# A change to a kernel

A Trainium2 kernel in Tile for eight cores. Each change is traced through the code before it is run; then its result is given, and at the end why.

## The inputs

From the reference program:

~~~python
kernel_name = 'mk_adj_resnorm_d2_adj_r2_c1d30c'
~~~

The reference program's inputs, by name, type and shape, before any split over the cores:

~~~text
x: bfloat16 [64, 128, 256]
adj: bfloat16 [64, 128, 128]
nodemask: bfloat16 [64, 128]
L0_gnn_Wqk: bfloat16 [256, 512]
L0_gnn_Wv: bfloat16 [256, 256]
L1_gnn_Wq_w: bfloat16 [256, 256]
L1_gnn_Wq_b: bfloat16 [256]
L1_gnn_Wk_w: bfloat16 [256, 256]
L1_gnn_Wk_b: bfloat16 [256]
L1_gnn_Wv_w: bfloat16 [256, 256]
L1_gnn_Wv_b: bfloat16 [256]
~~~

## The kernel

This version passes the check below.

~~~python
import concourse.bass as bass
import concourse.tile as tile
from concourse import mybir
from concourse.libnrt import (
    PhysicalAddress,
    get_dma_mask_from_physical,
    logical_to_physical_core_id,
)
from concourse.masks import make_identity
BF = mybir.dt.bfloat16
F32 = mybir.dt.float32
ACT = mybir.ActivationFunctionType
ALU = mybir.AluOpType
AX = mybir.AxisListType
ET = mybir.EngineType
NG = 8
N = 128
D = 256
GS = 2
NQ = NG // GS
EPS = 1e-5
CORES = ("core_a", "core_b", "hbm")
def input_shard_spec():
    return {
        "x": (CORES, None, None),
        "adj": (CORES, None, None),
        "nodemask": (CORES, None),
    }
def kernel(tc: tile.TileContext, ins: dict, outs: list) -> None:
    nc = tc.nc
    x, adj, nodemask = ins["x"], ins["adj"], ins["nodemask"]
    out = outs[0]
    with (
        tc.sbuf_pool(name="const", bufs=1) as cp,
        tc.sbuf_pool(name="work", bufs=2) as wp,
        tc.psum_pool(name="ps", bufs=1) as pp,
    ):
        land = cp.tile([N, 7, NG, D], BF, name="land")
        fin = cp.tile([N, NG, D], BF, name="fin")
        x_sb = [cp.tile([N, GS, D], BF, name=f"x{q}") for q in range(NQ)]
        a_sb = [cp.tile([N, GS, N], BF, name=f"a{q}") for q in range(NQ)]
        wqk = cp.tile([128, 2, 2 * D], BF, name="wqk")
        wv0 = cp.tile([128, 2, D], BF, name="wv0")
        wq1 = cp.tile([128, 2, D], BF, name="wq1")
        wk1 = cp.tile([128, 2, D], BF, name="wk1")
        wv1 = cp.tile([128, 2, D], BF, name="wv1")
        bqc = cp.tile([128, 2], BF, name="bqc")
        bvr = cp.tile([1, D], BF, name="bvr")
        msk = cp.tile([GS, NQ, N], BF, name="msk")
        xr = x.rearrange("g n d -> n g d")
        ar = adj.rearrange("g i j -> i g j")
        def wload(eng, t, name):
            eng.dma_start(out=t[:], in_=ins[name].rearrange("(b p) e -> p b e", p=128))
        wload(nc.sync, wqk, "L0_gnn_Wqk")
        nc.scalar.dma_start(out=x_sb[0][:], in_=xr[:, 0:GS, :])
        nc.sync.dma_start(out=a_sb[0][:], in_=ar[:, 0:GS, :])
        wload(nc.scalar, wv0, "L0_gnn_Wv")
        nc.gpsimd.dma_start(
            out=msk[:], in_=nodemask.rearrange("(q g) n -> g q n", g=GS)
        )
        nc.sync.dma_start(out=x_sb[1][:], in_=xr[:, GS : 2 * GS, :])
        nc.sync.dma_start(out=a_sb[1][:], in_=ar[:, GS : 2 * GS, :])
        wload(nc.sync, wq1, "L1_gnn_Wq_w")
        wload(nc.sync, wk1, "L1_gnn_Wk_w")
        wload(nc.sync, wv1, "L1_gnn_Wv_w")
        nc.gpsimd.dma_start(out=bqc[:], in_=ins["L1_gnn_Wq_b"].rearrange("(b p) -> p b", p=128))
        nc.gpsimd.dma_start(out=bvr[:], in_=ins["L1_gnn_Wv_b"].rearrange("(o d) -> o d", o=1))
        for q in range(2, NQ):
            nc.sync.dma_start(out=x_sb[q][:], in_=xr[:, q * GS : (q + 1) * GS, :])
            nc.sync.dma_start(out=a_sb[q][:], in_=ar[:, q * GS : (q + 1) * GS, :])
        epst = cp.tile([128, 1], F32, name="epst")
        nc.vector.memset(epst[:], EPS)
        warm = cp.tile([128, 1], F32, name="warm")
        nc.scalar.activation(out=warm[:], in_=epst[:], func=ACT.Ln)
        ident = cp.tile([128, 128], BF, name="ident")
        make_identity(nc, ident[:])
        onesr = cp.tile([1, D], BF, name="onesr")
        nc.vector.memset(onesr[:], 1.0)
        onesc = cp.tile([128, 1], BF, name="onesc")
        nc.vector.memset(onesc[:], 1.0)
        with tc.collective(
            replica_groups=[list(range(8))], shared_outs=[land[:]], sems=NQ
        ) as cc:
            mskn = cp.tile([GS, NQ, N], F32, name="mskn")
            nc.vector.tensor_scalar(
                out=mskn[:], in0=msk[:], scalar1=-1.0 / 16.0, scalar2=None, op0=ALU.mult
            )
            sel = cp.tile([128, NQ, GS * (GS + 1)], BF, name="sel")
            nc.vector.memset(sel[:], 0.0)
            mk_ps = pp.tile([128, NQ, GS], BF, name="mk_ps", tag="sm")
            for q in range(NQ):
                nc.tensor.transpose(mk_ps[:, q, :], msk[:, q, :], ident[0:GS, 0:GS])
            nc.vector.tensor_copy(
                out=sel[:].rearrange("p q (g k) -> p q g k", k=GS + 1)[:, :, :, 0],
                in_=mk_ps[:],
            )
            qkT_ps = pp.tile([128, 2, 2, D], BF, name="qkT_ps", tag="tr", bufs=2)
            for h in range(2):
                for ab in range(2):
                    for db in range(2):
                        nc.tensor.transpose(
                            qkT_ps[:, h, ab, db * 128 : (db + 1) * 128],
                            wqk[:, db, h * D + ab * 128 : h * D + (ab + 1) * 128],
                            ident[:],
                        )
            qkT = cp.tile([128, 2, 2, D], BF, name="qkT")
            nc.vector.tensor_copy(out=qkT[:], in_=qkT_ps[:])
            m_ps = pp.tile([128, 2, D], F32, name="m_ps", tag="tz")
            for db in range(2):
                for ab in range(2):
                    nc.tensor.matmul(
                        m_ps[:, db, :],
                        lhsT=qkT[:, 0, ab, db * 128 : (db + 1) * 128],
                        rhs=qkT[:, 1, ab, :],
                        start=ab == 0,
                        stop=ab == 1,
                    )
            m_sb = cp.tile([128, 2, D], BF, name="m_sb")
            nc.scalar.copy(out=m_sb[:], in_=m_ps[:])
            a1 = cp.tile([128, 2, D], BF, name="a1")
            wv1T = cp.tile([128, 2, D], BF, name="wv1T")
            crow = cp.tile([1, D], BF, name="crow")
            def prep_l1():
                a_ps = pp.tile([128, 2, D], F32, name="a_ps", tag="tz")
                for db in range(2):
                    for ob in range(2):
                        nc.tensor.matmul(
                            a_ps[:, db, :],
                            lhsT=wq1[:, ob, db * 128 : (db + 1) * 128],
                            rhs=wk1[:, ob, :],
                            start=ob == 0,
                            stop=ob == 1,
                        )
                nc.scalar.copy(out=a1[:], in_=a_ps[:])
                c_ps = pp.tile([1, D], F32, name="c_ps", tag="sm")
                for ob in range(2):
                    nc.tensor.matmul(
                        c_ps[:],
                        lhsT=bqc[:, ob : ob + 1],
                        rhs=wk1[:, ob, :],
                        start=ob == 0,
                        stop=ob == 1,
                    )
                nc.scalar.copy(out=crow[:], in_=c_ps[:])
                vT_ps = pp.tile([128, 2, D], BF, name="vT_ps", tag="tr", bufs=2)
                for ob in range(2):
                    for db in range(2):
                        nc.tensor.transpose(
                            vT_ps[:, db, ob * 128 : (ob + 1) * 128],
                            wv1[:, ob, db * 128 : (db + 1) * 128],
                            ident[:],
                        )
                nc.vector.tensor_copy(out=wv1T[:], in_=vT_ps[:])
            W = GS * N
            x1s, aTs = {}, {}
            def norm_stats(y, tagp):
                st = wp.tile([128, GS, 6], F32, name="st", tag="st" + tagp)
                mv = wp.tile([128, GS, 2], F32, name="mv", tag="mv" + tagp)
                rs = wp.tile([128, GS], F32, name="rs", tag="rsd" + tagp)
                for g in range(GS):
                    nc.vector.bn_stats(out=st[:, g, :], in_=y[:, g, :])
                    nc.vector.bn_aggr(out=mv[:, g, :], in_=st[:, g, :])
                ln = wp.tile([128, GS], F32, name="ln", tag="ln" + tagp)
                nc.scalar.activation(out=ln[:], in_=mv[:, :, 1], func=ACT.Ln, bias=epst[:])
                nc.scalar.activation(out=rs[:], in_=ln[:], func=ACT.Exp, scale=-0.5)
                return mv, rs
            def layer0(q):
                xs, as_ = x_sb[q], a_sb[q]
                tr = pp.tile([128, 3, W], BF, name="tr", tag="tr", bufs=2)
                for g in range(GS):
                    for db in range(2):
                        nc.tensor.transpose(
                            tr[:, db, g * N : (g + 1) * N],
                            xs[:, g, db * 128 : (db + 1) * 128],
                            ident[:],
                        )
                    nc.tensor.transpose(
                        tr[:, 2, g * N : (g + 1) * N], as_[:, g, :], ident[:]
                    )
                xaT = wp.tile([128, 3, W], BF, name="xaT", tag="xaT", bufs=3)
                nc.vector.tensor_copy(out=xaT[:], in_=tr[:])
                aTs[q] = xaT
                t_ps = pp.tile([128, 2, W], F32, name="t_ps", tag="tz")
                for eb in range(2):
                    for db in range(2):
                        nc.tensor.matmul(
                            t_ps[:, eb, :],
                            lhsT=m_sb[:, db, eb * 128 : (eb + 1) * 128],
                            rhs=xaT[:, db, :],
                            start=db == 0,
                            stop=db == 1,
                        )
                t_sb = wp.tile([128, 2, W], BF, name="t_sb")
                nc.scalar.copy(out=t_sb[:], in_=t_ps[:])
                r_ps = pp.tile([128, W], F32, name="r_ps", tag="rs")
                v_ps = pp.tile([128, GS, D], F32, name="v_ps", tag="v", bufs=3)
                for g in range(GS):
                    for db in range(2):
                        nc.tensor.matmul(
                            v_ps[:, g, :],
                            lhsT=xaT[:, db, g * N : (g + 1) * N],
                            rhs=wv0[:, db, :],
                            start=db == 0,
                            stop=db == 1,
                        )
                for g in range(GS):
                    for eb in range(2):
                        nc.tensor.matmul(
                            r_ps[:, g * N : (g + 1) * N],
                            lhsT=xaT[:, eb, g * N : (g + 1) * N],
                            rhs=t_sb[:, eb, g * N : (g + 1) * N],
                            start=eb == 0,
                            stop=eb == 1,
                        )
                ra = wp.tile([128, W], BF, name="ra")
                nc.vector.tensor_tensor(out=ra[:], in0=r_ps[:], in1=xaT[:, 2, :], op=ALU.mult)
                w_ps = pp.tile([GS, N], F32, name="w_ps", tag="sm")
                for g in range(GS):
                    nc.tensor.matmul(
                        w_ps[:],
                        lhsT=sel[:, q, g * GS : (g + 1) * GS],
                        rhs=ra[:, g * N : (g + 1) * N],
                        start=g == 0,
                        stop=g == GS - 1,
                    )
                nw = wp.tile([GS, N], F32, name="nw")
                nc.vector.tensor_tensor(out=nw[:], in0=w_ps[:], in1=mskn[:, q, :], op=ALU.mult)
                nmx = wp.tile([GS, 1], F32, name="nmx")
                nc.vector.tensor_reduce(out=nmx[:], in_=nw[:], axis=AX.X, op=ALU.min)
                ex = wp.tile([GS, N], F32, name="ex")
                es = wp.tile([GS, 1], F32, name="es")
                nc.scalar.activation(
                    out=ex[:], in_=nw[:], func=ACT.Exp, bias=nmx[:], scale=-1.0, accum_out=es[:]
                )
                er = wp.tile([GS, 1], F32, name="er")
                nc.vector.reciprocal(out=er[:], in_=es[:])
                exn = wp.tile([GS, N], BF, name="exn")
                nc.vector.tensor_scalar(
                    out=exn[:], in0=ex[:], scalar1=er[:], scalar2=None, op0=ALU.mult
                )
                p_ps = pp.tile([128, GS], BF, name="p_ps", tag="sm")
                nc.tensor.transpose(p_ps[:], exn[:], ident[0:GS, 0:GS])
                p_sb = wp.tile([128, GS], F32, name="p_sb")
                nc.vector.tensor_copy(out=p_sb[:], in_=p_ps[:])
                y = wp.tile([128, GS, D], BF, name="y")
                for g in range(GS):
                    nc.vector.scalar_tensor_tensor(
                        out=y[:, g, :], in0=v_ps[:, g, :], scalar=p_sb[:, g : g + 1],
                        in1=xs[:, g, :], op0=ALU.mult, op1=ALU.add,
                    )
                mv, rs = norm_stats(y, "0")
                x1 = wp.tile([128, GS, D], BF, name="x1", tag="x1", bufs=3)
                for g in range(GS):
                    nc.vector.tensor_scalar(
                        out=x1[:, g, :], in0=y[:, g, :], scalar1=mv[:, g, 0:1],
                        scalar2=rs[:, g : g + 1], op0=ALU.subtract, op1=ALU.mult,
                    )
                x1s[q] = x1
            def layer1(q):
                x1, aT = x1s[q], aTs[q]
                tr = pp.tile([128, 2, W], BF, name="tr1", tag="tr", bufs=2)
                for g in range(GS):
                    for db in range(2):
                        nc.tensor.transpose(
                            tr[:, db, g * N : (g + 1) * N],
                            x1[:, g, db * 128 : (db + 1) * 128],
                            ident[:],
                        )
                xT = wp.tile([128, 2, W], BF, name="xT1")
                nc.vector.tensor_copy(out=xT[:], in_=tr[:])
                z_ps = pp.tile([128, 2, W], F32, name="z_ps", tag="tz")
                for eb in range(2):
                    nc.tensor.matmul(
                        z_ps[:, eb, :], lhsT=crow[:, eb * 128 : (eb + 1) * 128],
                        rhs=onesr[:, 0:W], start=True, stop=False,
                    )
                    for db in range(2):
                        nc.tensor.matmul(
                            z_ps[:, eb, :],
                            lhsT=a1[:, db, eb * 128 : (eb + 1) * 128],
                            rhs=xT[:, db, :],
                            start=False,
                            stop=db == 1,
                        )
                z_sb = wp.tile([128, 2, W], BF, name="z_sb")
                nc.scalar.copy(out=z_sb[:], in_=z_ps[:])
                v_ps = pp.tile([128, GS, D], F32, name="v1_ps", tag="v", bufs=3)
                for g in range(GS):
                    nc.tensor.matmul(
                        v_ps[:, g, :], lhsT=onesr[:, 0:N], rhs=bvr[:], start=True, stop=False
                    )
                    for db in range(2):
                        nc.tensor.matmul(
                            v_ps[:, g, :],
                            lhsT=xT[:, db, g * N : (g + 1) * N],
                            rhs=wv1T[:, db, :],
                            start=False,
                            stop=db == 1,
                        )
                v1 = wp.tile([128, GS, D], BF, name="v1")
                nc.scalar.copy(out=v1[:], in_=v_ps[:])
                s_ps = pp.tile([128, W], F32, name="s_ps", tag="rs")
                for g in range(GS):
                    for eb in range(2):
                        nc.tensor.matmul(
                            s_ps[:, g * N : (g + 1) * N],
                            lhsT=xT[:, eb, g * N : (g + 1) * N],
                            rhs=z_sb[:, eb, g * N : (g + 1) * N],
                            start=eb == 0,
                            stop=eb == 1,
                        )
                e1 = wp.tile([128, W], BF, name="e1")
                nc.scalar.activation(out=e1[:], in_=s_ps[:], func=ACT.Exp)
                ea = wp.tile([128, W], BF, name="ea")
                nc.vector.tensor_tensor(out=ea[:], in0=e1[:], in1=aT[:, 2, :], op=ALU.mult)
                o_ps = pp.tile([128, GS, D], F32, name="o_ps", tag="v", bufs=3)
                n_ps = pp.tile([128, GS], F32, name="n_ps", tag="sm")
                for g in range(GS):
                    lt = ea[:, g * N : (g + 1) * N]
                    nc.tensor.matmul(n_ps[:, g : g + 1], lhsT=lt, rhs=onesc[:], start=True, stop=True)
                    nc.tensor.matmul(o_ps[:, g, :], lhsT=lt, rhs=v1[:, g, :], start=True, stop=True)
                rn = wp.tile([128, GS], F32, name="rn")
                nc.vector.reciprocal(out=rn[:], in_=n_ps[:])
                y = wp.tile([128, GS, D], BF, name="y2")
                for g in range(GS):
                    nc.vector.scalar_tensor_tensor(
                        out=y[:, g, :], in0=o_ps[:, g, :], scalar=rn[:, g : g + 1],
                        in1=x1[:, g, :], op0=ALU.mult, op1=ALU.add,
                    )
                mv, rs = norm_stats(y, "1")
                for g in range(GS):
                    nc.vector.tensor_scalar(
                        out=fin[:, q * GS + g, :], in0=y[:, g, :], scalar1=mv[:, g, 0:1],
                        scalar2=rs[:, g : g + 1], op0=ALU.subtract, op1=ALU.mult,
                    )
            prep_l1()
            layer0(0)
            for q in range(1, NQ):
                layer0(q)
                layer1(q - 1)
            layer1(NQ - 1)
            for arm in tc.SwitchCoreId([ET.Pool, ET.SP]):
                lg = arm.logical
                rank = lg % 8
                if rank:
                    node = arm.node_id_4
                    dst = PhysicalAddress.from_phys(
                        logical_to_physical_core_id(lg - rank, node & 1, trn_type="TRN2"),
                        node_id=node,
                    )
                    mask = get_dma_mask_from_physical(arm.pa.phys, dst.phys)
                    for q in range(NQ):
                        cc.remote_dma(
                            land[:, rank - 1, q * GS : (q + 1) * GS, :],
                            fin[:, q * GS : (q + 1) * GS, :],
                            remote_sem=cc.sems[q],
                            pid=dst.pnc,
                            routing_id=dst.rid,
                            dma_engine_mask=mask,
                        )
                else:
                    node = arm.node_id_4
                    tot = 0
                    cc.wait_entry_barrier(synchronizes=[land[:]])
                    for r in range(1, 8):
                        ps = logical_to_physical_core_id(lg + r, node & 1, trn_type="TRN2")
                        tot += bin(get_dma_mask_from_physical(ps, arm.pa.phys)).count("1")
                    outv = out.rearrange("(r g) n d -> n r g d", g=NG)
                    for q in range(NQ):
                        gsl = slice(q * GS, (q + 1) * GS)
                        nc.sync.dma_start(out=outv[:, 0, gsl, :], in_=fin[:, gsl, :])
                        cc.wait_inc(cc.sems[q], tot, acquire=[land[:, :, gsl, :]])
                        for g in range(q * GS, (q + 1) * GS):
                            nc.sync.dma_start(out=outv[:, 1:8, g, :], in_=land[:, :, g, :])
~~~

## The check

Each version is built for the chip and then run in the instruction-level simulator with its race detector on. The run must end, and the outputs must be finite and agree with the reference within bounds. A version can fail by a data race, a semaphore race, a deadlock, NaN or inf, wrong values, a read of memory that it has not written, or a refusal by the build. The simulator fills memory that was never written with NaN and refuses most reads of bytes that still belong to an earlier tile. Tile gives a tile its slot at its first write; tiles of one tag take their slots in the order in which the code first writes them, while other ready work may be reordered; a deadlock over slots is found when the kernel is built.

## Change 1, to the kernel above

~~~diff
--- before.py
+++ after.py
@@ -45,7 +45,8 @@
         wk1 = cp.tile([128, 2, D], BF, name="wk1")
         wv1 = cp.tile([128, 2, D], BF, name="wv1")
         bqc = cp.tile([128, 2], BF, name="bqc")
-        bvr = cp.tile([1, D], BF, name="bvr")
+        bvp = cp.tile([128, D], BF, name="bvp")
+        nc.gpsimd.memset(bvp[:], 0.0)
         msk = cp.tile([GS, NQ, N], BF, name="msk")
         xr = x.rearrange("g n d -> n g d")
         ar = adj.rearrange("g i j -> i g j")
@@ -64,17 +65,16 @@
         wload(nc.sync, wk1, "L1_gnn_Wk_w")
         wload(nc.sync, wv1, "L1_gnn_Wv_w")
         nc.gpsimd.dma_start(out=bqc[:], in_=ins["L1_gnn_Wq_b"].rearrange("(b p) -> p b", p=128))
-        nc.gpsimd.dma_start(out=bvr[:], in_=ins["L1_gnn_Wv_b"].rearrange("(o d) -> o d", o=1))
+        nc.gpsimd.dma_start(out=bvp[0:1, :], in_=ins["L1_gnn_Wv_b"].rearrange("(o d) -> o d", o=1))
         for q in range(2, NQ):
             nc.sync.dma_start(out=x_sb[q][:], in_=xr[:, q * GS : (q + 1) * GS, :])
             nc.sync.dma_start(out=a_sb[q][:], in_=ar[:, q * GS : (q + 1) * GS, :])
-        epst = cp.tile([128, 1], F32, name="epst")
-        nc.vector.memset(epst[:], EPS)
         warm = cp.tile([128, 1], F32, name="warm")
-        nc.scalar.activation(out=warm[:], in_=epst[:], func=ACT.Ln)
+        nc.vector.memset(warm[:], 0.0)
+        nc.scalar.activation(out=warm[:], in_=warm[:], func=ACT.Exp)
         ident = cp.tile([128, 128], BF, name="ident")
         make_identity(nc, ident[:])
-        onesr = cp.tile([1, D], BF, name="onesr")
+        onesr = cp.tile([128, N], BF, name="onesr")
         nc.vector.memset(onesr[:], 1.0)
         onesc = cp.tile([128, 1], BF, name="onesc")
         nc.vector.memset(onesc[:], 1.0)
@@ -94,34 +94,11 @@
                 out=sel[:].rearrange("p q (g k) -> p q g k", k=GS + 1)[:, :, :, 0],
                 in_=mk_ps[:],
             )
-            qkT_ps = pp.tile([128, 2, 2, D], BF, name="qkT_ps", tag="tr", bufs=2)
-            for h in range(2):
-                for ab in range(2):
-                    for db in range(2):
-                        nc.tensor.transpose(
-                            qkT_ps[:, h, ab, db * 128 : (db + 1) * 128],
-                            wqk[:, db, h * D + ab * 128 : h * D + (ab + 1) * 128],
-                            ident[:],
-                        )
-            qkT = cp.tile([128, 2, 2, D], BF, name="qkT")
-            nc.vector.tensor_copy(out=qkT[:], in_=qkT_ps[:])
-            m_ps = pp.tile([128, 2, D], F32, name="m_ps", tag="tz")
-            for db in range(2):
-                for ab in range(2):
-                    nc.tensor.matmul(
-                        m_ps[:, db, :],
-                        lhsT=qkT[:, 0, ab, db * 128 : (db + 1) * 128],
-                        rhs=qkT[:, 1, ab, :],
-                        start=ab == 0,
-                        stop=ab == 1,
-                    )
-            m_sb = cp.tile([128, 2, D], BF, name="m_sb")
-            nc.scalar.copy(out=m_sb[:], in_=m_ps[:])
             a1 = cp.tile([128, 2, D], BF, name="a1")
             wv1T = cp.tile([128, 2, D], BF, name="wv1T")
-            crow = cp.tile([1, D], BF, name="crow")
+            ccol = cp.tile([128, 2], F32, name="ccol")
             def prep_l1():
-                a_ps = pp.tile([128, 2, D], F32, name="a_ps", tag="tz")
+                a_ps = pp.tile([128, 2, D], F32, name="a_ps", tag="tz", bufs=2)
                 for db in range(2):
                     for ob in range(2):
                         nc.tensor.matmul(
@@ -132,16 +109,17 @@
                             stop=ob == 1,
                         )
                 nc.scalar.copy(out=a1[:], in_=a_ps[:])
-                c_ps = pp.tile([1, D], F32, name="c_ps", tag="sm")
-                for ob in range(2):
-                    nc.tensor.matmul(
-                        c_ps[:],
-                        lhsT=bqc[:, ob : ob + 1],
-                        rhs=wk1[:, ob, :],
-                        start=ob == 0,
-                        stop=ob == 1,
-                    )
-                nc.scalar.copy(out=crow[:], in_=c_ps[:])
+                c_ps = pp.tile([128, 2], F32, name="c_ps", tag="sm")
+                for eb in range(2):
+                    for ob in range(2):
+                        nc.tensor.matmul(
+                            c_ps[:, eb : eb + 1],
+                            lhsT=wk1[:, ob, eb * 128 : (eb + 1) * 128],
+                            rhs=bqc[:, ob : ob + 1],
+                            start=ob == 0,
+                            stop=ob == 1,
+                        )
+                nc.vector.tensor_copy(out=ccol[:], in_=c_ps[:])
                 vT_ps = pp.tile([128, 2, D], BF, name="vT_ps", tag="tr", bufs=2)
                 for ob in range(2):
                     for db in range(2):
@@ -160,9 +138,10 @@
                 for g in range(GS):
                     nc.vector.bn_stats(out=st[:, g, :], in_=y[:, g, :])
                     nc.vector.bn_aggr(out=mv[:, g, :], in_=st[:, g, :])
-                ln = wp.tile([128, GS], F32, name="ln", tag="ln" + tagp)
-                nc.scalar.activation(out=ln[:], in_=mv[:, :, 1], func=ACT.Ln, bias=epst[:])
-                nc.scalar.activation(out=rs[:], in_=ln[:], func=ACT.Exp, scale=-0.5)
+                nc.gpsimd.tensor_scalar(
+                    out=rs[:], in0=mv[:, :, 1], scalar1=EPS, scalar2=-0.5,
+                    op0=ALU.add, op1=ALU.pow,
+                )
                 return mv, rs
             def layer0(q):
                 xs, as_ = x_sb[q], a_sb[q]
@@ -180,35 +159,29 @@
                 xaT = wp.tile([128, 3, W], BF, name="xaT", tag="xaT", bufs=3)
                 nc.vector.tensor_copy(out=xaT[:], in_=tr[:])
                 aTs[q] = xaT
-                t_ps = pp.tile([128, 2, W], F32, name="t_ps", tag="tz")
-                for eb in range(2):
-                    for db in range(2):
-                        nc.tensor.matmul(
-                            t_ps[:, eb, :],
-                            lhsT=m_sb[:, db, eb * 128 : (eb + 1) * 128],
-                            rhs=xaT[:, db, :],
-                            start=db == 0,
-                            stop=db == 1,
-                        )
-                t_sb = wp.tile([128, 2, W], BF, name="t_sb")
-                nc.scalar.copy(out=t_sb[:], in_=t_ps[:])
+                qk = []
+                for h in range(2):
+                    t_ps = pp.tile([128, 2, W], F32, name="t_ps", tag="tz", bufs=2)
+                    for ab in range(2):
+                        for db in range(2):
+                            nc.tensor.matmul(
+                                t_ps[:, ab, :],
+                                lhsT=wqk[:, db, h * D + ab * 128 : h * D + (ab + 1) * 128],
+                                rhs=xaT[:, db, :],
+                                start=db == 0,
+                                stop=db == 1,
+                            )
+                    t_sb = wp.tile([128, 2, W], BF, name="t_sb", tag=f"t_sb{h}")
+                    nc.scalar.copy(out=t_sb[:], in_=t_ps[:])
+                    qk.append(t_sb)
+                qT, kT = qk
                 r_ps = pp.tile([128, W], F32, name="r_ps", tag="rs")
-                v_ps = pp.tile([128, GS, D], F32, name="v_ps", tag="v", bufs=3)
-                for g in range(GS):
-                    for db in range(2):
-                        nc.tensor.matmul(
-                            v_ps[:, g, :],
-                            lhsT=xaT[:, db, g * N : (g + 1) * N],
-                            rhs=wv0[:, db, :],
-                            start=db == 0,
-                            stop=db == 1,
-                        )
                 for g in range(GS):
                     for eb in range(2):
                         nc.tensor.matmul(
                             r_ps[:, g * N : (g + 1) * N],
-                            lhsT=xaT[:, eb, g * N : (g + 1) * N],
-                            rhs=t_sb[:, eb, g * N : (g + 1) * N],
+                            lhsT=kT[:, eb, g * N : (g + 1) * N],
+                            rhs=qT[:, eb, g * N : (g + 1) * N],
                             start=eb == 0,
                             stop=eb == 1,
                         )
@@ -223,6 +196,16 @@
                         start=g == 0,
                         stop=g == GS - 1,
                     )
+                v_ps = pp.tile([128, GS, D], F32, name="v_ps", tag="v", bufs=2)
+                for g in range(GS):
+                    for db in range(2):
+                        nc.tensor.matmul(
+                            v_ps[:, g, :],
+                            lhsT=xaT[:, db, g * N : (g + 1) * N],
+                            rhs=wv0[:, db, :],
+                            start=db == 0,
+                            stop=db == 1,
+                        )
                 nw = wp.tile([GS, N], F32, name="nw")
                 nc.vector.tensor_tensor(out=nw[:], in0=w_ps[:], in1=mskn[:, q, :], op=ALU.mult)
                 nmx = wp.tile([GS, 1], F32, name="nmx")
@@ -242,16 +225,17 @@
                 nc.tensor.transpose(p_ps[:], exn[:], ident[0:GS, 0:GS])
                 p_sb = wp.tile([128, GS], F32, name="p_sb")
                 nc.vector.tensor_copy(out=p_sb[:], in_=p_ps[:])
+                pv = wp.tile([128, GS, D], BF, name="pv")
+                for g in range(GS):
+                    nc.scalar.activation(
+                        out=pv[:, g, :], in_=v_ps[:, g, :], func=ACT.Copy, scale=p_sb[:, g : g + 1]
+                    )
                 y = wp.tile([128, GS, D], BF, name="y")
-                for g in range(GS):
-                    nc.vector.scalar_tensor_tensor(
-                        out=y[:, g, :], in0=v_ps[:, g, :], scalar=p_sb[:, g : g + 1],
-                        in1=xs[:, g, :], op0=ALU.mult, op1=ALU.add,
-                    )
+                nc.vector.tensor_tensor(out=y[:], in0=pv[:], in1=xs[:], op=ALU.add)
                 mv, rs = norm_stats(y, "0")
                 x1 = wp.tile([128, GS, D], BF, name="x1", tag="x1", bufs=3)
                 for g in range(GS):
-                    nc.vector.tensor_scalar(
+                    nc.gpsimd.tensor_scalar(
                         out=x1[:, g, :], in0=y[:, g, :], scalar1=mv[:, g, 0:1],
                         scalar2=rs[:, g : g + 1], op0=ALU.subtract, op1=ALU.mult,
                     )
@@ -268,26 +252,26 @@
                         )
                 xT = wp.tile([128, 2, W], BF, name="xT1")
                 nc.vector.tensor_copy(out=xT[:], in_=tr[:])
-                z_ps = pp.tile([128, 2, W], F32, name="z_ps", tag="tz")
+                z_ps = pp.tile([128, 2, W], F32, name="z_ps", tag="tz", bufs=2)
+                z_sb = wp.tile([128, 2, W], BF, name="z_sb")
                 for eb in range(2):
-                    nc.tensor.matmul(
-                        z_ps[:, eb, :], lhsT=crow[:, eb * 128 : (eb + 1) * 128],
-                        rhs=onesr[:, 0:W], start=True, stop=False,
-                    )
                     for db in range(2):
                         nc.tensor.matmul(
                             z_ps[:, eb, :],
                             lhsT=a1[:, db, eb * 128 : (eb + 1) * 128],
                             rhs=xT[:, db, :],
-                            start=False,
+                            start=db == 0,
                             stop=db == 1,
                         )
-                z_sb = wp.tile([128, 2, W], BF, name="z_sb")
-                nc.scalar.copy(out=z_sb[:], in_=z_ps[:])
-                v_ps = pp.tile([128, GS, D], F32, name="v1_ps", tag="v", bufs=3)
+                for eb in range(2):
+                    nc.scalar.activation(
+                        out=z_sb[:, eb, :], in_=z_ps[:, eb, :], func=ACT.Identity,
+                        bias=ccol[:, eb : eb + 1],
+                    )
+                v_ps = pp.tile([128, GS, D], F32, name="v1_ps", tag="v", bufs=2)
                 for g in range(GS):
                     nc.tensor.matmul(
-                        v_ps[:, g, :], lhsT=onesr[:, 0:N], rhs=bvr[:], start=True, stop=False
+                        v_ps[:, g, :], lhsT=onesr[:], rhs=bvp[:], start=True, stop=False
                     )
                     for db in range(2):
                         nc.tensor.matmul(
@@ -313,7 +297,7 @@
                 nc.scalar.activation(out=e1[:], in_=s_ps[:], func=ACT.Exp)
                 ea = wp.tile([128, W], BF, name="ea")
                 nc.vector.tensor_tensor(out=ea[:], in0=e1[:], in1=aT[:, 2, :], op=ALU.mult)
-                o_ps = pp.tile([128, GS, D], F32, name="o_ps", tag="v", bufs=3)
+                o_ps = pp.tile([128, GS, D], F32, name="o_ps", tag="v", bufs=2)
                 n_ps = pp.tile([128, GS], F32, name="n_ps", tag="sm")
                 for g in range(GS):
                     lt = ea[:, g * N : (g + 1) * N]
@@ -329,46 +313,49 @@
                     )
                 mv, rs = norm_stats(y, "1")
                 for g in range(GS):
-                    nc.vector.tensor_scalar(
+                    nc.gpsimd.tensor_scalar(
                         out=fin[:, q * GS + g, :], in0=y[:, g, :], scalar1=mv[:, g, 0:1],
                         scalar2=rs[:, g : g + 1], op0=ALU.subtract, op1=ALU.mult,
                     )
-            prep_l1()
-            layer0(0)
-            for q in range(1, NQ):
-                layer0(q)
-                layer1(q - 1)
-            layer1(NQ - 1)
-            for arm in tc.SwitchCoreId([ET.Pool, ET.SP]):
-                lg = arm.logical
-                rank = lg % 8
-                if rank:
-                    node = arm.node_id_4
-                    dst = PhysicalAddress.from_phys(
-                        logical_to_physical_core_id(lg - rank, node & 1, trn_type="TRN2"),
-                        node_id=node,
-                    )
-                    mask = get_dma_mask_from_physical(arm.pa.phys, dst.phys)
-                    for q in range(NQ):
+            def route(arm):
+                lg, node = arm.logical, arm.node_id_4
+                root = PhysicalAddress.from_phys(
+                    logical_to_physical_core_id(lg - lg % 8, node & 1, trn_type="TRN2"),
+                    node_id=node,
+                )
+                return lg % 8, root, get_dma_mask_from_physical(arm.pa.phys, root.phys)
+            def ship(q):
+                gsl = slice(q * GS, (q + 1) * GS)
+                outv = out.rearrange("(r g) n d -> n r g d", g=NG)
+                for arm in tc.SwitchCoreId([ET.Pool, ET.SP]):
+                    rank, root, mask = route(arm)
+                    if rank:
                         cc.remote_dma(
-                            land[:, rank - 1, q * GS : (q + 1) * GS, :],
-                            fin[:, q * GS : (q + 1) * GS, :],
+                            land[:, rank - 1, gsl, :],
+                            fin[:, gsl, :],
                             remote_sem=cc.sems[q],
-                            pid=dst.pnc,
-                            routing_id=dst.rid,
+                            pid=root.pnc,
+                            routing_id=root.rid,
                             dma_engine_mask=mask,
                         )
-                else:
-                    node = arm.node_id_4
-                    tot = 0
-                    cc.wait_entry_barrier(synchronizes=[land[:]])
-                    for r in range(1, 8):
-                        ps = logical_to_physical_core_id(lg + r, node & 1, trn_type="TRN2")
-                        tot += bin(get_dma_mask_from_physical(ps, arm.pa.phys)).count("1")
-                    outv = out.rearrange("(r g) n d -> n r g d", g=NG)
-                    for q in range(NQ):
-                        gsl = slice(q * GS, (q + 1) * GS)
+                    else:
+                        if q == 0:
+                            cc.wait_entry_barrier(synchronizes=[land[:]])
+                        tot = 0
+                        for r in range(1, 8):
+                            ps = logical_to_physical_core_id(
+                                arm.logical + r, arm.node_id_4 & 1, trn_type="TRN2"
+                            )
+                            tot += bin(get_dma_mask_from_physical(ps, root.phys)).count("1")
                         nc.sync.dma_start(out=outv[:, 0, gsl, :], in_=fin[:, gsl, :])
                         cc.wait_inc(cc.sems[q], tot, acquire=[land[:, :, gsl, :]])
                         for g in range(q * GS, (q + 1) * GS):
                             nc.sync.dma_start(out=outv[:, 1:8, g, :], in_=land[:, :, g, :])
+            layer0(0)
+            prep_l1()
+            for q in range(1, NQ):
+                layer0(q)
+                layer1(q - 1)
+                ship(q - 1)
+            layer1(NQ - 1)
+            ship(NQ - 1)
~~~

### Trace

1. Hunks in the diff's order.
 - `bvr` [1, D] becomes `bvp` [128, D], zeroed on GpSimd; the bias DMA targets `bvp[0:1, :]`.
 - `epst` goes; `warm` is zeroed and passed through Exp. `onesr` becomes [128, N].
 - The `qkT_ps`, `qkT`, `m_ps`, `m_sb` block goes. `crow` becomes `ccol` [128, 2] F32. Tag `tz` gets bufs=2.
 - `c_ps` becomes [128, 2] with operands swapped.
 - `norm_stats` uses one GpSimd `tensor_scalar` with add and pow.
 - `layer0`: separate `qT` and `kT`, tags `t_sb0`/`t_sb1`; `v_ps` moves after `w_ps`; tag `v` drops to bufs=2; `pv` is new; `x1` is written on GpSimd.
 - `layer1`: the bias moves into an Identity activation; `bvp` feeds `v1_ps`; `fin` is written on GpSimd.
 - The final switch becomes `route` and `ship(q)`, called four times; `prep_l1` follows `layer0(0)`.

2. PSUM space. `sm` 1, `tr` 2, `tz` 2, `rs` 1, `v` 2 gives 8 banks. The largest tiles are [128, 2, 256] F32, 2048 bytes, one bank; `tr` is 3 × 256 × 2 = 1536 bytes. The old sum was 1+2+1+1+3 = 8. All eight banks are used and none is exceeded.

3. Does `bvp` give the same bias? `nc.gpsimd.memset(bvp[:], 0.0)` writes all 128 rows, then the DMA overwrites row 0. Both name the same tile, so the overlap orders the DMA behind the memset. The matmul `lhsT=onesr[:], rhs=bvp[:]` contracts 128 rows: one bias row plus 127 zeros, each times 1.0. The output is [128, 256], the bias on every partition. Then `start=False` matmuls add xT·wv1T. For g=1 the `start=True` clears the bank's bits, but g=0 has finished and its data stays.

4. Removed names. `epst` was read by `warm` and the Ln bias; both reads are gone. `m_sb` was read by the old `t_ps`, `crow` by the old `z_ps`, `bvr` by `v1_ps`; all are replaced. `warm` is written by `nc.vector.memset(warm[:], 0.0)` before its in-place Exp. No stale name remains.

5. Is the layer 0 product the same? Old: M[d,e] = Σ_a Wq[d,a]Wk[e,a], t[e,i] = Σ_d M[d,e]x[i,d], r[j,i] = Σ_e x[j,e]t[e,i]. New: with h=0, qT[a,i] = Σ_d Wq[d,a]x[i,d]; with h=1, kT likewise. `lhsT=kT`, `rhs=qT` gives r[j,i] = Σ_a k[j,a]q[i,a]. The orientation matches, so the product with `xaT[:, 2, :]` is unchanged. Last slice for h=1, ab=1: 256+128 = 384 to 512, inside 2·D = 512.

6. `c_ps`. out[e, eb] = Σ_o wk1[o, eb·128+e]·bqc[o], the old `crow` entry laid along partitions. The eb=1 group's `start` clears bits over the bank, and the PSUM page of the Trainium skill says only bits are cleared, not data; eb=0 already stopped, so column 0 survives. In `z_ps` the bias belongs to e, the partition, so `bias=ccol[:, eb : eb + 1]` adds the right value. Both columns are written before `layer1(0)`, since `prep_l1()` precedes it.

7. GpSimd operands. `mv` F32, `rs`, `y`, `x1` and `fin` are all SBUF tiles, so the ban on PSUM is kept. (var+EPS)^-0.5 equals exp(-0.5·ln(var+EPS)). The two [128,1] scalars are both F32. `x1` reads `rs`, just written by the same engine; the skill's GPSIMD page warns that consecutive Pool instructions do not synchronise cores, but each partition's `rs` and `mv` is read on the same partition, and the tile dependency is recorded. Whether pow is legal on this engine the Trainium skill does not say; no printed rule refuses it.

8. `pv`. ScalarE reads `v_ps` in PSUM with a per-partition F32 scale from `p_sb` and writes bf16 to SBUF. Then `y = pv + xs`, both SBUF inputs starting at partition 0, so no quadrant hazard. One extra bf16 rounding of pv is about 2^-9 relative, comparable with the bf16 rounding `y` already gets.

9. Can slots deadlock? Order on `v`: v(0), v(1), v1(0), o(0), v(2), v1(1), o(1), ..., v1(3), o(3). v1(0) needs the slot of v(0) or v(1), released by `pv(0)` or `pv(1)`, which need p_ps(0) and p_ps(1). o(0) needs the slot of v(1) or v1(0), the latter released by the `v1` copy. Order on `sm`: mk, w(0), p(0), c, w(1), p(1), n(0). n(0) needs p(1) copied, earlier work. v(2) needs the slot of v(1) or v1(0), read by `pv(1)` and by the `v1` copy. At the end o(3) needs the slot of o(2) or v1(3), all earlier. Every release depends only on earlier code.

10. `tz`: t0q, t0k, a, t1q, t1k, z(0). a_ps takes the slot of t0q, released by its ScalarE copy. `tr`: tr(0), vT, tr(1), tr1(0): two slots, each released by a copy. `xaT` and `x1` have bufs=3, and at most q and q-1 are live. Clear.

11. `ship(q)`. Trip 0 comes after `layer1(0)`, so `fin[:, 0:2]` is written; trip 2 sends 4:6 after `layer1(2)`; trip 3 sends 6:8 last. Each q uses its own `cc.sems[q]`, so increments for one chunk cannot meet another's wait. `tot` sums the same seven masks with `root.phys`; on rank 0, `lg - lg % 8` is lg, so it equals the old destination.

12. Could a mid-program wait hang? Rank 0 may stall Pool or SP at `wait_inc` for chunk 0 while its own later norms need Pool. The senders need their own compute and the entry signal, not rank 0's later results. The wait is met without a cycle. The input loads depend on nothing in `ship`.

13. Is `land` ordered on reads? Each store reads `land[:, :, g, :]` after `acquire=[land[:, :, gsl, :]]` of its own chunk. The entry barrier runs once at q == 0 on the root, covering all of `land`, ahead of the later blocks. Output slices are disjoint.

14. `route` also evaluates `get_dma_mask_from_physical(arm.pa.phys, root.phys)` on rank 0, source equal to destination, which the old code never asked. The result is unused there. Its body is not printed, so no refusal can be claimed.

15. Weighing: arithmetic, slots, banks and semaphores all close. The riskiest new access is the chunked transfer from mid-program switches, closed by `cc.wait_inc(cc.sems[q], tot, acquire=[land[:, :, gsl, :]])`. What remains is unseen builder behaviour: the self mask, pow on GpSimd, and four switches in one collective. The forecast is a pass.

Verdict before the run: it passes the check (chance of passing: 74 in 100).

### Result

The version was refused by the build.

~~~text
AssertionError: tensor_scalar on nc.gpsimd: op0=add and op1=pow must each be one of bypass, add, subtract, mult, max, min, is_equal, is_gt, is_ge, is_le, is_lt, the Pool engine's TENSOR_SCALAR op set (neuron-cc: NCC_IXCG966 "Instruction engine check failed (Pool)"; a bit-vector op pair is a Vector-engine-only form there, NCC_IBIR766). not_equal and the bit-vector ops run on nc.vector.tensor_scalar; divide, pow, mod and abs_max on neither engine's tensor_scalar
~~~

## Trying a fix

The message refuses `nc.gpsimd.tensor_scalar` with op0=add and op1=pow: pow is outside the Pool engine's listed set, and the message rules it out on `nc.vector.tensor_scalar` too. The only call with that pair is the one the change put in `norm_stats`, `op0=ALU.add, op1=ALU.pow`; both layers reach it. The other new Pool `tensor_scalar` calls, for `x1` and `fin`, use subtract and mult, which are listed. A repair has to supply (var + EPS)^-0.5 without pow in a `tensor_scalar`. Moving the call to VectorE would not do. The add can stay on GpSimd; `ACT.Ln` and then `ACT.Exp` with `scale=-0.5`, the pair the passing kernel used, give the root's inverse. With EPS already added, the removed `epst` is not needed.

~~~diff
--- before.py
+++ after.py
@@ -139,8 +139,11 @@
                     nc.vector.bn_stats(out=st[:, g, :], in_=y[:, g, :])
                     nc.vector.bn_aggr(out=mv[:, g, :], in_=st[:, g, :])
+                ve = wp.tile([128, GS], F32, name="ve", tag="ve" + tagp)
                 nc.gpsimd.tensor_scalar(
-                    out=rs[:], in0=mv[:, :, 1], scalar1=EPS, scalar2=-0.5,
-                    op0=ALU.add, op1=ALU.pow,
+                    out=ve[:], in0=mv[:, :, 1], scalar1=EPS, scalar2=None, op0=ALU.add
                 )
+                ln = wp.tile([128, GS], F32, name="ln", tag="ln" + tagp)
+                nc.scalar.activation(out=ln[:], in_=ve[:], func=ACT.Ln)
+                nc.scalar.activation(out=rs[:], in_=ln[:], func=ACT.Exp, scale=-0.5)
                 return mv, rs
             def layer0(q):
~~~

The Pool call now holds only add, which the message lists, and Ln and Exp ran in the passing kernel. Tags `ve` and `ln` add four [128, 2] F32 pairs of slots in SBUF, a few bytes per partition, and no PSUM. Each is written and read within one call, so no slot cycle arises. What the refusal may have hidden is the builder's view of four switches in one collective, with `cc.wait_entry_barrier` called only in the first; that is the main remaining risk. Chance of passing: 72 in 100.

The patched version passed the check.

The run confirms that add on GpSimd followed by Ln and Exp builds and agrees with the reference, and that the four switches with one entry barrier pass; the patched version was not run on a chip. The patch cures the fault. It gives up the single-instruction root and the change's removal of Ln from ScalarE. The eight new slots hold 64 bytes per partition before padding, not a few bytes; that is still small.

## Why change 1 failed

The rule that decides the case comes from the message: each op of a GpSimd `tensor_scalar` has to be in that engine's list, and a legal first op does not carry an illegal second one. Before the change, `norm_stats` was safe because Ln, with `bias=epst[:]`, and Exp ran as ScalarE activations, and every `tensor_scalar` of the kernel ran on VectorE with mult or subtract.

On a chip. The build refuses this version, so no program exists and nothing reaches a chip.

The trace in hindsight. Step 7 reached the line and went wrong. It checked the memory, the algebra and the scalar dtypes, asked whether pow is legal on this engine, and closed the question with "no printed rule refuses it". Not having found a rule was taken as permission. The printed code gave a warning: the passing kernel computed the same value with two activations, and pow appeared nowhere in it. That made pow an unproven operation; the exact op list comes from the message. Step 15 named pow among the unseen risks, yet the verdict still gave 74. The other two it named, the self mask and the four switches, remain in the patched version, and it passed.

One smaller slip. Step 12 speaks of rank 0 stalling Pool or SP at `wait_inc`. By default that call only declares a count and holds no engine. What waits for the count is the later `nc.sync.dma_start` that reads `land`, so the call does not hold Pool back from rank 0's norms.

To carry over. When a change moves arithmetic to a GpSimd `tensor_scalar`, check `op0` and `op1` each against that engine's allowed ops; pow is refused there and, by the message, on the Vector engine's `tensor_scalar` too.
